# The hand-over between phases: clearing, freeing and reusing the phase semaphores

A Trainium2 kernel in raw Bass, reviewed for correctness before it was run.

## The reference

~~~python
import numpy as np
import jax
import jax.numpy as jnp
def _softmax(x, axis=-1):
    return jax.nn.softmax(x, axis=axis)
def _gelu(x):
    return jax.nn.gelu(x, approximate=True)
def _silu(x):
    return jax.nn.silu(x)
def _sigmoid(x):
    return jax.nn.sigmoid(x)
def _layernorm(x, axis=-1, eps=1e-05):
    m = jnp.mean(x, axis=axis, keepdims=True)
    v = jnp.var(x, axis=axis, keepdims=True)
    return (x - m) / jnp.sqrt(v + eps)
def _scatter_add(tgt, idx, src, axis=0):
    return tgt.at[idx].add(src)
def _segment_sum(src, seg, n):
    return jax.ops.segment_sum(src, seg, n)
kernel_name = 'mk_gnn_ffn_d2_gnn_r16_51acbf'
def setup_inputs(seed: int=0):
    np.random.seed(seed)
    _w = jnp.asarray
    def _rec_inputs():
        import jax
        import jax.numpy as jnp
        _gk = jax.random.key(seed)
        x = -0.0002117 + 1 * jax.random.normal(jax.random.fold_in(_gk, 1), (6250, 256), jnp.float32)
        src = jax.random.randint(jax.random.fold_in(_gk, 2), (100000,), 0, 6250, jnp.int32)
        dst = jax.random.randint(jax.random.fold_in(_gk, 3), (100000,), 0, 6250, jnp.int32)
        _o = jnp.argsort(dst, stable=True)
        src = src[_o]
        dst = dst[_o]
        edge_attr_8 = -0.00019784 + 0.999804 * jax.random.normal(jax.random.fold_in(_gk, 12), (100000, 8), jnp.float32)
        edge_type_8 = jax.random.randint(jax.random.fold_in(_gk, 14), (100000,), 0, 8, jnp.int32)
        return (x, src, dst, edge_attr_8, edge_type_8)
    x, src, dst, edge_attr_8, edge_type_8 = _rec_inputs()
    def _L0_gnn_setup():
        import jax, jax.numpy as jnp
        import numpy as np
        N = 6250
        E = 50000
        FEAT = 256
        HEADS = 8
        HEAD_DIM = FEAT // HEADS
        SCALING = HEAD_DIM ** (-0.5)
        key = jax.random.key(seed)
        ks = jax.random.split(key, 8)
        w_scale = (2.0 / (FEAT + FEAT)) ** 0.5
        return {'nfeat': jax.random.normal(ks[0], (N, FEAT), dtype=jnp.float32), 'attn_bias': jax.random.normal(ks[1], (E, HEADS), dtype=jnp.float32), 'Wq': jax.random.normal(ks[2], (FEAT, FEAT), dtype=jnp.float32) * w_scale, 'Wk': jax.random.normal(ks[3], (FEAT, FEAT), dtype=jnp.float32) * w_scale, 'Wv': jax.random.normal(ks[4], (FEAT, FEAT), dtype=jnp.float32) * w_scale, 'Wo': jax.random.normal(ks[5], (FEAT, FEAT), dtype=jnp.float32) * w_scale, 'src': jax.random.randint(ks[6], (E,), 0, N, dtype=jnp.int32), 'dst': jax.random.randint(ks[7], (E,), 0, N, dtype=jnp.int32)}
    _L0_gnn_all = _L0_gnn_setup()
    _L0_gnn_in = {k: v for k, v in _L0_gnn_all.items() if k in ('Wq', 'Wk', 'Wv', 'Wo')}
    del _L0_gnn_all
    def _L0_ffn_setup():
        import jax, jax.numpy as jnp
        import numpy as np
        C = 256
        HID = 1024
        E = 8
        TEMP = 1.0
        key = jax.random.key(seed)
        ks = jax.random.split(key, 7)
        x = jax.random.normal(ks[0], (8, 1024, C), dtype=jnp.float32)
        W1 = jax.random.normal(ks[1], (C, HID), dtype=jnp.float32) * 0.02
        b1 = jnp.zeros((HID,), dtype=jnp.float32)
        Wg = jax.random.normal(ks[2], (HID, E), dtype=jnp.float32) * 0.02
        bg = jnp.zeros((E,), dtype=jnp.float32)
        Wd = jax.random.normal(ks[3], (E, HID, C), dtype=jnp.float32) * 0.02
        bd = jnp.zeros((E, C), dtype=jnp.float32)
        return {'x': x, 'W1': W1, 'b1': b1, 'Wg': Wg, 'bg': bg, 'Wd': Wd, 'bd': bd}
    _L0_ffn_all = _L0_ffn_setup()
    _L0_ffn_in = {k: v for k, v in _L0_ffn_all.items() if k in ('W1', 'b1', 'Wg', 'bg', 'Wd', 'bd')}
    del _L0_ffn_all
    def _L1_gnn_setup():
        import jax, jax.numpy as jnp
        import numpy as np
        N, E, R, H, D = (1875, 18750, 8, 8, 32)
        IN_F = 256
        NEG_SLOPE = 0.2
        key = jax.random.key(seed)
        k = jax.random.split(key, 6)
        x = jax.random.normal(k[0], (N, IN_F), dtype=jnp.float32)
        W = jax.random.normal(k[1], (R, H * D, IN_F), dtype=jnp.float32) * 0.05
        attn_src = jax.random.normal(k[2], (H, D), dtype=jnp.float32) * 0.1
        attn_dst = jax.random.normal(k[3], (H, D), dtype=jnp.float32) * 0.1
        edge_index = jax.random.randint(k[4], (2, E), 0, N, dtype=jnp.int64) if jax.config.read('jax_enable_x64') else jax.random.randint(k[4], (2, E), 0, N, dtype=jnp.int32)
        edge_type = jax.random.randint(k[5], (E,), 0, R, dtype=edge_index.dtype)
        return dict(x=x, W=W, attn_src=attn_src, attn_dst=attn_dst, edge_index=edge_index, edge_type=edge_type)
    _L1_gnn_all = _L1_gnn_setup()
    _L1_gnn_in = {k: v for k, v in _L1_gnn_all.items() if k in ('W', 'attn_src', 'attn_dst')}
    del _L1_gnn_all
    def _L1_ffn_setup():
        import jax, jax.numpy as jnp
        import numpy as np
        NUM_EXPERTS = 8
        TOP_K = 2
        B, S, D = (8, 512, 256)
        def _moe(tokens, router_w, w1, b1, w2, b2):
            N = tokens.shape[0]
            E = router_w.shape[0]
            logits = tokens.astype(jnp.float32) @ router_w.astype(jnp.float32).T
            probs = jax.nn.softmax(logits, axis=-1)
            rw, re = jax.lax.top_k(probs, TOP_K)
            if TOP_K > 1:
                rw = rw / jnp.maximum(rw.sum(-1, keepdims=True), 1e-12)
            rw = rw.astype(tokens.dtype)
            combine = jnp.zeros((N, E), tokens.dtype).at[jnp.arange(N)[:, None], re].set(rw)
            out = tokens
            for e in range(E):
                h = jax.nn.gelu(tokens @ w1[e] + b1[e], approximate=False)
                y = h @ w2[e] + b2[e]
                out = out + combine[:, e:e + 1] * y
            return out
        key = jax.random.key(seed)
        ks = jax.random.split(key, 4)
        scale = 1.0 / np.sqrt(D).astype(np.float32)
        return {'input_embeddings': jax.random.normal(ks[0], (B, S, D), jnp.float32), 'router_w': jax.random.normal(ks[1], (NUM_EXPERTS, D), jnp.float32) * scale, 'w1': jax.random.normal(ks[2], (NUM_EXPERTS, D, D), jnp.float32) * scale, 'b1': jnp.zeros((NUM_EXPERTS, D), jnp.float32), 'w2': jax.random.normal(ks[3], (NUM_EXPERTS, D, D), jnp.float32) * scale, 'b2': jnp.zeros((NUM_EXPERTS, D), jnp.float32)}
    _L1_ffn_all = _L1_ffn_setup()
    _L1_ffn_in = {k: v for k, v in _L1_ffn_all.items() if k in ('router_w', 'w1', 'b1', 'w2', 'b2')}
    del _L1_ffn_all
    return {'x': x, 'src': src, 'dst': dst, 'edge_attr_8': edge_attr_8, 'edge_type_8': edge_type_8, 'L0_gnn_Wq': _L0_gnn_in['Wq'], 'L0_gnn_Wk': _L0_gnn_in['Wk'], 'L0_gnn_Wv': _L0_gnn_in['Wv'], 'L0_gnn_Wo': _L0_gnn_in['Wo'], 'L0_ffn_W1': _L0_ffn_in['W1'], 'L0_ffn_b1': _L0_ffn_in['b1'], 'L0_ffn_Wg': _L0_ffn_in['Wg'], 'L0_ffn_bg': _L0_ffn_in['bg'], 'L0_ffn_Wd': _L0_ffn_in['Wd'], 'L0_ffn_bd': _L0_ffn_in['bd'], 'L1_gnn_W': _L1_gnn_in['W'], 'L1_gnn_attn_src': _L1_gnn_in['attn_src'], 'L1_gnn_attn_dst': _L1_gnn_in['attn_dst'], 'L1_ffn_router_w': _L1_ffn_in['router_w'], 'L1_ffn_w1': _L1_ffn_in['w1'], 'L1_ffn_b1': _L1_ffn_in['b1'], 'L1_ffn_w2': _L1_ffn_in['w2'], 'L1_ffn_b2': _L1_ffn_in['b2']}
def reference(x, src, dst, edge_attr_8, edge_type_8, L0_gnn_Wq, L0_gnn_Wk, L0_gnn_Wv, L0_gnn_Wo, L0_ffn_W1, L0_ffn_b1, L0_ffn_Wg, L0_ffn_bg, L0_ffn_Wd, L0_ffn_bd, L1_gnn_W, L1_gnn_attn_src, L1_gnn_attn_dst, L1_ffn_router_w, L1_ffn_w1, L1_ffn_b1, L1_ffn_w2, L1_ffn_b2):
    import jax
    import jax.numpy as jnp
    def _L0_gnn_ref(nfeat, attn_bias, Wq, Wk, Wv, Wo, src, dst):
        import jax, jax.numpy as jnp
        import numpy as np
        N = 6250
        E = 50000
        FEAT = 256
        HEADS = 8
        HEAD_DIM = FEAT // HEADS
        SCALING = HEAD_DIM ** (-0.5)
        n = nfeat.shape[0]
        q = (nfeat @ Wq.T).reshape(n, HEADS, HEAD_DIM) / SCALING
        k = (nfeat @ Wk.T).reshape(n, HEADS, HEAD_DIM)
        v = (nfeat @ Wv.T).reshape(n, HEADS, HEAD_DIM)
        attn = jnp.einsum('ehd,ehd->eh', k[src], q[dst])
        attn = attn + attn_bias
        m = jax.ops.segment_max(attn, dst, num_segments=n)
        a = jnp.exp(attn - m[dst])
        s = jax.ops.segment_sum(a, dst, num_segments=n)
        a = a / s[dst]
        out = jax.ops.segment_sum(v[src] * a[:, :, None], dst, num_segments=n)
        return out.reshape(n, FEAT) @ Wo.T
    def _L0_ffn_ref(x, W1, b1, Wg, bg, Wd, bd):
        import jax, jax.numpy as jnp
        import numpy as np
        C = 256
        HID = 1024
        E = 8
        TEMP = 1.0
        orig_shape = x.shape
        xf = x.reshape(-1, orig_shape[-1])
        H = jax.nn.gelu(xf @ W1 + b1, approximate=False)
        probs = jax.nn.softmax((H @ Wg + bg) / TEMP, axis=-1)
        assign = jnp.argmax(probs, axis=-1)
        out = jnp.zeros_like(xf)
        for e in range(Wd.shape[0]):
            y = H @ Wd[e] + bd[e]
            sel = (assign == e)[:, None]
            out = out + jnp.where(sel, probs[:, e:e + 1] * y, 0.0)
        return out.reshape(orig_shape)
    def _L1_gnn_ref(x, W, attn_src, attn_dst, edge_index, edge_type):
        import jax, jax.numpy as jnp
        import numpy as np
        N, E, R, H, D = (1875, 18750, 8, 8, 32)
        IN_F = 256
        NEG_SLOPE = 0.2
        n = x.shape[0]
        r = W.shape[0]
        h, d = attn_src.shape
        h_all = jnp.einsum('nf,rof->rno', x, W).reshape(r, n, h, d)
        src, dst = (edge_index[0], edge_index[1])
        h_src = h_all[edge_type, src]
        h_dst = h_all[edge_type, dst]
        scores = jnp.einsum('ehd,hd->eh', h_src, attn_src) + jnp.einsum('ehd,hd->eh', h_dst, attn_dst)
        scores = jnp.where(scores > 0, scores, NEG_SLOPE * scores)
        amax = jnp.maximum(jax.ops.segment_max(scores, dst, num_segments=n), 0.0)
        w = jnp.exp(scores - amax[dst])
        denom = jax.ops.segment_sum(w, dst, num_segments=n) + 1e-12
        w = w / denom[dst]
        msg = h_src * w[..., None]
        out = jax.ops.segment_sum(msg, dst, num_segments=n)
        return out.reshape(n, h * d)
    def _L1_ffn_ref(input_embeddings, router_w, w1, b1, w2, b2):
        import jax, jax.numpy as jnp
        import numpy as np
        NUM_EXPERTS = 8
        TOP_K = 2
        B, S, D = (8, 512, 256)
        def _moe(tokens, router_w, w1, b1, w2, b2):
            N = tokens.shape[0]
            E = router_w.shape[0]
            logits = tokens.astype(jnp.float32) @ router_w.astype(jnp.float32).T
            probs = jax.nn.softmax(logits, axis=-1)
            rw, re = jax.lax.top_k(probs, TOP_K)
            if TOP_K > 1:
                rw = rw / jnp.maximum(rw.sum(-1, keepdims=True), 1e-12)
            rw = rw.astype(tokens.dtype)
            combine = jnp.zeros((N, E), tokens.dtype).at[jnp.arange(N)[:, None], re].set(rw)
            out = tokens
            for e in range(E):
                h = jax.nn.gelu(tokens @ w1[e] + b1[e], approximate=False)
                y = h @ w2[e] + b2[e]
                out = out + combine[:, e:e + 1] * y
            return out
        b, s, d = input_embeddings.shape
        tokens = input_embeddings.reshape(b * s, d)
        return _moe(tokens, router_w, w1, b1, w2, b2).reshape(b, s, d)
    edge_index = jnp.stack([src, dst])
    x = x + _L0_gnn_ref(_layernorm(x, axis=-1), edge_attr_8, L0_gnn_Wq, L0_gnn_Wk, L0_gnn_Wv, L0_gnn_Wo, src, dst)
    x = x + _L0_ffn_ref(_layernorm(x, axis=-1)[None], L0_ffn_W1, L0_ffn_b1, L0_ffn_Wg, L0_ffn_bg, L0_ffn_Wd, L0_ffn_bd)[0]
    x = x + _L1_gnn_ref(_layernorm(x, axis=-1), L1_gnn_W, L1_gnn_attn_src, L1_gnn_attn_dst, edge_index, edge_type_8)
    x = x + _L1_ffn_ref(_layernorm(x, axis=-1)[None], L1_ffn_router_w, L1_ffn_w1, L1_ffn_b1, L1_ffn_w2, L1_ffn_b2)[0]
    return x
_drawn_inputs = setup_inputs
def setup_inputs(seed=0):
    import zlib
    import numpy as np
    out = dict(_drawn_inputs(seed))
    spreads = {'L0_ffn_b1': (0.0, 0.457),
     'L0_ffn_bg': (0.0, 0.376),
     'L0_ffn_bd': (0.0, 0.426),
     'L1_ffn_b1': (0.0, 0.376),
     'L1_ffn_b2': (0.0, 0.1)}
    factors = {'L0_ffn_Wg': 2.697, 'L0_ffn_Wd': 2.888}
    for name, (base, spread) in spreads.items():
        noise = np.random.default_rng([zlib.crc32(name.encode()), seed]).standard_normal(out[name].shape)
        drawn = base * np.exp(spread * noise) if base else spread * noise
        out[name] = jnp.asarray(drawn.astype(out[name].dtype))
    for name, factor in factors.items():
        out[name] = (out[name] * factor).astype(out[name].dtype)
    return out
~~~

## The kernel before

This version passed the check below.

Parts that the change does not touch are left out, as marked.

~~~python
from contextlib import ExitStack
import concourse.bass as bass
from concourse import mybir
ALU = mybir.AluOpType
ACT = mybir.ActivationFunctionType
AX = mybir.AxisListType
F32 = mybir.dt.float32
BF16 = mybir.dt.bfloat16
I32 = mybir.dt.int32
U32 = mybir.dt.uint32
P = 128
N, FEAT, HEADS = 6250, 256, 8
DH = FEAT // HEADS
E = 100000
RELS = 8
EXPERTS = 8
HID = 1024
BLOCKS = -(-N // P)
NPAD = BLOCKS * P
LAST_BLOCK = (N - 1) // P
PAD_NODE = LAST_BLOCK * P + P - 1
TILES = -(-E // P)
WIDE = -(-TILES // 2)
TROWS = 2 * WIDE + 2
IT = 16
PAIRS = IT // 2
CHUNKS = 16
STEPS = -(-2 * (WIDE + LAST_BLOCK) // IT) * IT
ITS = STEPS // IT
SPAD = STEPS + IT
CS = SPAD // CHUNKS
SGROUPS = -(-SPAD // P)
CLEN = CS * P
assert CS * CHUNKS == SPAD
SINGLES = -(-(TILES + LAST_BLOCK) // IT) * IT
SINGLES_PAD = SINGLES + IT
assert -(-SINGLES_PAD // P) == SGROUPS and SINGLES_PAD <= SPAD
BIG = 1e30
SORTED = (NPAD + EXPERTS * (P - 1)) // P
SORTED += SORTED % 2
REGION = NPAD + P
SPARE = EXPERTS * REGION
TOP = 2
CHUNK = 5
SORTED2 = (TOP * NPAD + EXPERTS * (P - 1)) // P
ROW2 = FEAT + 4
QSCALE = float(DH) ** 0.5
LN_EPS = 1e-5
NUMC = FEAT + HEADS
class Shared:
    pass
def new_sem(nc, m, name):
    m.phase_sems.append(nc.alloc_semaphore(name=name))
    return m.phase_sems[-1]
def end_phase(nc, m):
    nc.clear_and_free_semaphores(m.phase_sems)
    m.phase_sems = []
    nc.all_engine_barrier(sem_only=True)
def sems(nc, m, prefix, names):
    return {n: new_sem(nc, m, f"{prefix}_{n}") for n in names.split()}
def hold(eng, m):
    eng.sem_inc(m.passed, 1)
class Link:
    def __init__(self, eng, sem):
        self.eng, self.sem, self.n = eng, sem, 0
    def __call__(self, ins):
        self.n += 1
        ins.then_inc(self.sem, 1)
        self.eng.wait_ge(self.sem, self.n)
def constants(nc, m):
    with ExitStack() as ctx:
        s = sems(nc, m, "const", "raw pool link")
        tmp = ctx.enter_context(nc.sbuf_tensor("const_i", [P, 128], I32))
        hm = ctx.enter_context(nc.sbuf_tensor("const_h", [P, 16], I32))
        hf = ctx.enter_context(nc.sbuf_tensor("const_hf", [P, 16], F32))
        block = ctx.enter_context(nc.Block(no_gpsimd_drain=True))
        @block.gpsimd
        def _(pool):
            link = Link(pool, s["pool"])
            link(pool.memset(m.ident[:, :], 0.0))
            link(pool.affine_select(out=m.ident[:, :], in_=m.ident[:, :], compare_op=ALU.not_equal, fill=1.0,
                                    base=0, pattern=[[-1, 128]], channel_multiplier=1))
            pool.iota(tmp[:, :], pattern=[[1, 128]], base=0, channel_multiplier=0).then_inc(s["raw"], 1)
            pool.iota(hm[:, :], pattern=[[128, 2], [-DH, 8]], base=0, channel_multiplier=1).then_inc(s["raw"], 1)
            pool.memset(m.e_const[:, :], 2.718281828459045)
            pool.memset(m.mhalf[:, :], -0.5)
            link(pool.memset(m.ones_row[:, :], 1.0))
        @block.vector
        def _(dve):
            link = Link(dve, s["link"])
            dve.wait_ge(s["raw"], 2)
            dve.wait_ge(s["pool"], 2)
            dve.tensor_copy(m.iota_f[:, :], tmp[:, :])
            dve.tensor_copy(m.ident_b[:, :], m.ident[:, :])
            dve.tensor_copy(m.row_no[:, :], hm[:, 0:1])
            link(dve.tensor_copy(hf[:, :], hm[:, :]))
            link(dve.tensor_scalar(m.hmask[:, :], hf[:, :], -0.5, None, ALU.is_gt))
            link(dve.tensor_scalar(hf[:, :], hf[:, :], DH - 0.5, None, ALU.is_lt))
            link(dve.tensor_tensor(m.hmask[:, :], m.hmask[:, :], hf[:, :], ALU.mult))
def shared(nc, ctx, m):
    sb = lambda n, sh, dt: ctx.enter_context(nc.sbuf_tensor(n, sh, dt))
    m.phase_sems = []
    m.passed = ctx.enter_context(nc.semaphore("passed"))
    m.ident = sb("ident", [P, P], F32)
    m.ident_b = sb("ident_b", [P, P], BF16)
    m.iota_f = sb("iota_f", [P, P], F32)
    m.ones_row = sb("ones_row", [1, P], F32)
    m.e_const = sb("e_const", [P, HEADS], F32)
    m.mhalf = sb("mhalf", [P, 1], F32)
    m.hmask = sb("hmask", [P, 16], F32)
    m.block_of = sb("block_of", [1, SPAD], I32)
    m.same = sb("same", [P, SPAD], F32)
    m.idx_src = sb("idx_src", [P, SPAD], I32)
    m.dst_in = sb("dst_in", [P, SPAD], F32)
    m.row_no = sb("row_no", [P, 1], F32)
def has(t, count):
    return not isinstance(t, int) or 0 <= t < count
def need(eng, sem, value):
    if not isinstance(value, int) or value > 0:
        eng.wait_ge(sem, value)
def every_period(eng, body, periods):
    for k in range(periods):
        body(k, k % 3, k // 3)
def landed(turn, back):
    return turn + (1 if back else 0)
class LoopLink:
    def __init__(self, eng, sem, it, per):
        self.eng, self.sem, self.it, self.per, self.n = eng, sem, it, per, 0
    def __call__(self, ins):
        self.n += 1
        ins.then_inc(self.sem, 1)
        self.eng.wait_ge(self.sem, self.it * self.per + self.n)
def attention_layer(nc, m, d):
    FLOOR = -1e38
    G = ITS
    PERIODS = G + 2
    RING = 3
    QUADS = IT // 4
    BANKS = 2
    LEAD = 3
    OWN = PAIRS - 1
    SUMS = 2
    ROW = 2 * FEAT + HEADS
    assert PAIRS % BANKS == 0
    with ExitStack() as ctx:
        s = sems(nc, m, "attn", "staged far masks turned turned_sb q_rows product reduced st_turned biased scan rows row_sums rows_l "
                 "cols most neg exp w_turned w_copied rows_f fac_in fac_out fac_less factor rescaled rescale weighted moved sums added "
                 "cleared last_weighted")
        kv_in = [[new_sem(nc, m, f"attn_kv_in{i}_{q}") for q in range(QUADS)] for i in range(RING)]
        runs_in = [new_sem(nc, m, f"attn_runs_in{i}") for i in range(RING)]
        sb = lambda nm, sh, dt: ctx.enter_context(nc.sbuf_tensor(f"attn_{nm}", sh, dt))
        KV = sb("KV", [P, RING * IT, ROW], F32)
        stage = sb("stage", [P, RING * IT], I32)
        OHB = sb("OHB", [P, IT, P], BF16)
        far = sb("far", [P, 4, P], F32)
        OHT = sb("OHT", [P, IT, P], F32)
        ST = sb("ST", [P, HEADS * IT], F32)
        A = sb("A", [P, P], F32)
        B = sb("B", [P, P], F32)
        EX = sb("EX", [P, P], F32)
        runs = sb("runs", [P, RING, 3 * P], F32)
        bias = sb("bias", [P, RING, P], F32)
        lw = sb("lw", [1, RING, HEADS * IT + 1], F32)
        lb = sb("lb", [1, RING, HEADS, IT], F32)
        carry = sb("carry", [1, HEADS, IT], F32)
        ahead = sb("ahead", [1, HEADS * IT], F32)
        back = sb("back", [1, HEADS * IT + 1], F32)
        fac = sb("fac", [1, 4, HEADS], F32)
        FAC = sb("FAC", [P, HEADS], F32)
        TP = [ctx.enter_context(nc.psum_tensor(f"attn_TP{i}", [P, 1024], BF16)) for i in range(2)]
        QP = [ctx.enter_context(nc.psum_tensor(f"attn_QP{i}", [P, 2 * FEAT], F32)) for i in range(BANKS)]
        CH = ctx.enter_context(nc.psum_tensor("attn_CH", [P, 512], F32))
        SP = [ctx.enter_context(nc.psum_tensor(f"attn_SP{i}", [P, 512], F32)) for i in range(SUMS)]
        WB = ctx.enter_context(nc.psum_tensor("attn_WB", [P, 512], F32))
        T, W = CH[:, 0:P], WB[:, 0:P]
        weights = W.rearrange("p (h s) -> p s h", s=IT)
        row_f, row_l = CH[0:1, 2 * P:3 * P], CH[0:1, 3 * P:4 * P]
        col_f, col_l, pfac = CH[:, P:P + 1], CH[:, P + 1:P + 2], CH[:, 2 * P:2 * P + HEADS]
        query = lambda blk: m.node[:, bass.ds(blk * NUMC + NUMC, FEAT)]
        def blocks_of(g, engine):
            return nc.values_load_multi_w_load_instructions(m.block_of[0:1, bass.ds(g * PAIRS, PAIRS)], engines=[engine], min_val=0,
                                                            max_val=LAST_BLOCK, skip_runtime_bounds_check_because="each is a pair's "
                                                            "block number")[1]
        with nc.Block(no_gpsimd_drain=True) as block:
            @block.sync
            def _(sp):
                def body(k, i, turn):
                    if has(k, G):
                        need(sp, s["rows_f"], (k - RING + 1) * 3)
                        sp.dma_start(runs[:, i, :],
                                     d["runs"][bass.ds(k * IT, IT), :].unsqueeze(0).to_broadcast([HEADS, IT, 3 * P])).then_inc(runs_in[i], 16)
                        sp.dma_start(bias[:, i, :],
                                     d["bias"][bass.ds(k * IT, IT), :].rearrange("s (h e) -> h s e", e=P)).then_inc(runs_in[i], 16)
                        line = lambda j: d["links"][j * SGROUPS:(j + 1) * SGROUPS, :].rearrange("k p -> (k p)")[
                            bass.ds(k * IT, IT)].rearrange("(o s) -> o s", o=1)
                        every_head = lambda row: row[:, 0:IT - 1].unsqueeze(1).to_broadcast([1, HEADS, IT - 1])
                        sp.dma_start(lw[0:1, i, 0:HEADS * IT].rearrange("o (h s) -> o h s", s=IT)[:, :, 1:IT], every_head(line(0))
                                     ).then_inc(runs_in[i], 16)
                        sp.dma_start(lw[0:1, i, HEADS * IT:HEADS * IT + 1], line(0)[:, IT - 1:IT]).then_inc(runs_in[i], 16)
                        sp.dma_start(lb[0:1, i, :, 0:IT - 1], every_head(line(1))).then_inc(runs_in[i], 16)
                sp.wait_ge(s["cleared"], 1)
                every_period(sp, body, PERIODS)
            @block.gpsimd
            def _(pool):
                def body(k, i, turn):
                    if has(k, G):
                        pool.wait_ge(s["staged"], k + 1)
                        for u in range(IT):
                            if u % 2 == 0:
                                need(pool, s["sums"], (k - RING) * PAIRS + (u // 2 + 1))
                            pool.indirect_dma_start(out=KV[:, i * IT + u, 0:2 * FEAT], out_offset=None, in_=d["kv_tab"][:, :],
                                                    in_offset=bass.IndirectOffsetOnAxis(ap=stage[:, i * IT + u:i * IT + u + 1], axis=0)
                                                    ).then_inc(kv_in[i][u // 4], 16)
                every_period(pool, body, PERIODS)
            @block.scalar
            def _(act):
                def restage(k, i):
                    if has(k, G):
                        act.copy(stage[:, i * IT:(i + 1) * IT], m.idx_src[:, bass.ds(k * IT, IT)]).then_inc(s["staged"], 1)
                def to_sbuf(k, q):
                    if has(k, G):
                        need(act, s["q_rows"], (k - 1) * PAIRS + (2 * q + 2))
                        act.wait_ge(s["turned"], k * QUADS + (q + 1))
                        act.copy(OHT[:, 4 * q:4 * q + 4, :].rearrange("p a b -> p (a b)"), TP[q % 2][:, 0:512]).then_inc(s["turned_sb"], 1)
                def move_masks(k, i, q):
                    if has(k, G):
                        act.wait_ge(s["reduced"], k * PAIRS + (2 * q + 2))
                        act.copy(KV[:, i * IT + 4 * q:i * IT + 4 * q + 4, 0:P], OHB[:, 4 * q:4 * q + 4, :]).then_inc(s["moved"], 1)
                def weigh_last(c, j):
                    if has(c, G):
                        for u in (IT - 2, IT - 1):
                            at = j * IT + u
                            for h in range(HEADS):
                                mm = act.activation(KV[:, at, FEAT + h * DH:FEAT + (h + 1) * DH],
                                                    KV[:, at, FEAT + h * DH:FEAT + (h + 1) * DH], ACT.Identity,
                                                    scale=KV[:, at, 2 * FEAT + h:2 * FEAT + h + 1])
                        mm.then_inc(s["last_weighted"], 1)
                def distances(k, q):
                    if has(k, G):
                        need(act, s["masks"], k * QUADS + q)
                        for n in range(4):
                            act.activation(far[:, n, :], m.iota_f[:, :], ACT.Abs, scale=-1.0,
                                           bias=m.dst_in[:, bass.ds(k * IT + 4 * q + n, 1)]).then_inc(s["far"], 1)
                def masks(k, q):
                    if has(k, G):
                        need(act, s["moved"], (k - 1) * QUADS + (q + 1))
                        need(act, s["turned"], (k - 1) * QUADS + (q + 1))
                        act.wait_ge(s["far"], k * IT + (4 * q + 4))
                        act.activation(OHB[:, 4 * q:4 * q + 4, :], far[:, :, :], ACT.Relu, scale=-1.0, bias=1.0).then_inc(s["masks"], 1)
                def body(k, i, turn):
                    g, j = k - 1, (i + 2) % 3
                    to_sbuf(k, 2)
                    if has(g, G):
                        for q in range(QUADS):
                            act.wait_ge(kv_in[j][q], landed(turn, j != 2) * (16 * 4))
                    restage(k + 2, j)
                    distances(k, 3)
                    move_masks(k, i, 0)
# ... lines 259 to 293 left out
            def _(pe):
# ... lines 295 to 301 left out
                def dst_rows(k, i, blks, v):
                    if has(k, G) and v < PAIRS:
                        pe.wait_ge(s["turned_sb"], k * QUADS + (v // 2 + 1))
                        need(pe, s["product"], k * PAIRS + (v + 1 - BANKS))
                        for u in (2 * v, 2 * v + 1):
                            mm = pe.matmul(QP[v % BANKS][:, (u % 2) * FEAT:(u % 2 + 1) * FEAT], OHT[:, u, :], query(blks[v]),
                                           start=True, stop=True)
                        mm.then_inc(s["q_rows"], 1)
                def sum_pair(c, j, v):
# ... lines 311 to 322 left out
                def body(k, i, turn):
# ... lines 324 to 327 left out
                    if has(g, G):
                        pe.wait_ge(s["reduced"], (g + 1) * PAIRS)
                        need(pe, s["rescaled"], g)
                        pe.matmul(T, ST[:, :], m.ident[:, :], start=True, stop=False).then_inc(s["st_turned"], 1)
                        pe.wait_ge(runs_in[j], landed(turn, j != 2) * (16 * 5))
                        pe.matmul(T, m.ident[:, :], bias[:, j, :], start=False, stop=True).then_inc(s["biased"], 1)
                    dst_rows(k, i, to, 1)
                    sum_pair(c, n, 0)
# ... lines 336 to 365 left out
                    if has(g, G):
                        pe.wait_ge(s["fac_less"], g + 1)
                        pe.wait_ge(s["w_copied"], g + 1)
                        pe.matmul(pfac, KV[0:1, j * IT, 0:P], fac[0:1, 3, :], start=True, stop=True).then_inc(s["factor"], 1)
                for q in range(2):
                    turn_masks(0, q)
# ... lines 372 to 516 left out
def norm_front(nc, m, ctx, name, tiles, banks=2, rows=2):
    f = Shared()
    f.s = sems(nc, m, name, "stats mv eps rstd normed turned yT")
    sb = lambda nm, sh, dt: ctx.enter_context(nc.sbuf_tensor(f"{name}_{nm}", sh, dt))
# ... lines 521 to 526 left out
    T = [ctx.enter_context(nc.psum_tensor(f"{name}_T{i}", [P, 512], F32)) for i in range(banks)]
# ... lines 528 to 556 left out
def project_with_tables(nc, m, d):
    with ExitStack() as ctx:
# ... lines 559 to 563 left out
        sb = lambda nm, sh, dt: ctx.enter_context(nc.sbuf_tensor(f"qkv_{nm}", sh, dt))
        f = norm_front(nc, m, ctx, "qkv", BLOCKS)
        W = sb("W", [P, 2, 3 * FEAT], F32)
        X = sb("X", [P, 2, FEAT], F32)
        KV = sb("KV", [P, 2, 2 * FEAT], F32)
        Q = [ctx.enter_context(nc.psum_tensor(f"qkv_Q{i}", [P, 512], F32)) for i in range(2)]
        KVP = [ctx.enter_context(nc.psum_tensor(f"qkv_KV{i}", [P, 512], F32)) for i in range(2)]
        LEAD = 5
        FULL = SGROUPS - 1
        left = SPAD - FULL * P
        pb = lambda nm, sh, dt: ctx.enter_context(nc.sbuf_tensor(f"prep_{nm}", sh, dt))
# ... lines 575 to 602 left out
        pt = ctx.enter_context(nc.psum_tensor("prep_pt", [P, 2, 512], F32))
        flat = d["dst_steps"].rearrange("o n -> (o n)")
        steps = d["jf"].rearrange("k p -> (k p)")
        iterations = range(-LEAD, BLOCKS + 1)
        with nc.Block(no_gpsimd_drain=True) as block:
            @block.sync
            def _(sp):
# ... lines 610 to 823 left out
            def _(pe):
# ... lines 825 to 829 left out
                def tables(t):
                    if t == -3:
                        pe.wait_ge(p["ends"], 1)
                        pe.matmul(pt[:, 0, 0:WIDE], m.ones_row[0:1, :], last_f[0:1, :], start=True, stop=True).then_inc(p["ends"], 1)
                    if t == 4:
                        pe.wait_ge(p["bsel"], 1)
# ... lines 836 to 880 left out
def attend_and_route(nc, m, d):
    KC = HID // P
    with ExitStack() as ctx:
# ... lines 884 to 887 left out
        ROWS = 10
        LAG = 3 + BLOCKS % 2
        BOTH = 2 * EXPERTS
        sb = lambda nm, sh, dt: ctx.enter_context(nc.sbuf_tensor(f"gate_{nm}", sh, dt))
# ... lines 892 to 921 left out
        X = sb("X", [P, 2, FEAT], F32)
        O = sb("O", [P, 2, FEAT], F32)
        OT = sb("OT", [P, 2, FEAT], F32)
        HT = m.sd[:, 0:2 * HID].rearrange("p (i c) -> p i c", c=HID)
        r = sb("r", [P, 2, HEADS], F32)
        most = sb("most", [P, 1], F32)
        LS = sb("LS", [P, 2, EXPERTS], F32)
        logits = sb("logits", [P, EXPERTS], F32)
        TO = ctx.enter_context(nc.psum_tensor("gate_TO", [P, 512], F32))
        OUT = ctx.enter_context(nc.psum_tensor("gate_OUT", [P, 512], F32))
        LG = ctx.enter_context(nc.psum_tensor("gate_LG", [P, 512], F32))
        CNT = ctx.enter_context(nc.psum_tensor("gate_CNT", [P, 512], F32))
        within, total = CNT[:, 0:BOTH], CNT[:, BOTH:2 * BOTH]
        HB = [ctx.enter_context(nc.psum_tensor(f"gate_HB{i}", [P, 512], F32)) for i in range(2)]
        LOADS = 5
        LEAD = 6
        node = lambda t, a, b: m.node[:, bass.ds(t * NUMC + a, b - a)]
        def written_out(body):
            for t in range(-LEAD, BLOCKS + LAG):
                body(t, t % 2)
        with nc.Block(no_gpsimd_drain=True) as block:
            @block.sync
            def _(sp):
# ... lines 945 to 1013 left out
            def _(pe):
                pe.wait_ge(s["wo"], 32)
                def body(t, i):
# ... lines 1017 to 1030 left out
                    if n % 2 == 0 and has(n, BLOCKS):
                        pe.wait_ge(s["edges"], 2)
                        pe.wait_ge(s["share"], (n // 2 + 1) * 8)
                        need(pe, s["place"], n // 2 * 6)
                        pe.matmul(within, before[:, :], hot[:, :], start=True, stop=True)
                        pe.matmul(total, ones[:, :], hot[:, :], start=True, stop=True).then_inc(s["counted"], 1)
                    n = t + 4
                    if has(n, BLOCKS):
# ... lines 1039 to 1205 left out
def hidden_features(pe, s, yT, W1, HB, turned, t):
    KC = HID // P
# ... lines 1208 to 1216 left out
def expert_of_sorted(nc, m, d):
    KC = HID // P
    with ExitStack() as ctx:
# ... lines 1220 to 1222 left out
        sb = lambda nm, sh, dt: ctx.enter_context(nc.sbuf_tensor(f"exp_{nm}", sh, dt))
        W1, b1, Wd = m.W1, m.b1, m.Wd
        bd = sb("bd", [P, EXPERTS * FEAT], F32)
        Y = sb("Y", [P, 2, FEAT], F32)
        YT = sb("YT", [P, 2, FEAT], F32)
        HT = sb("HT", [P, 2, HID], F32)
        R = sb("R", [P, 2, FEAT], F32)
        T = [ctx.enter_context(nc.psum_tensor(f"exp_T{i}", [P, 512], F32)) for i in range(2)]
        HB = [ctx.enter_context(nc.psum_tensor(f"exp_HB{i}", [P, 512], F32)) for i in range(2)]
        RB = [ctx.enter_context(nc.psum_tensor(f"exp_RB{i}", [P, 512], F32)) for i in range(2)]
        LEAD = 4
        with nc.Block(no_gpsimd_drain=True) as block:
            @block.sync
            def _(sp):
# ... lines 1237 to 1307 left out
def project_relations(nc, m, d):
    RH = RELS * HEADS
    with ExitStack() as ctx:
# ... lines 1311 to 1317 left out
        sb = lambda nm, sh, dt: ctx.enter_context(nc.sbuf_tensor(f"pr_{nm}", sh, dt))
        f = norm_front(nc, m, ctx, "pr", BLOCKS, banks=1)
        WX = m.WX
        WN = sb("WN", [P, 2, RELS * FEAT], F32)
        heads = sb("heads", [P, 4], F32)
        AB = sb("AB", [P, 2, 2 * HEADS], F32)
        fold = lambda h, r: SP_[h][:, r * 2 * HEADS:(r + 1) * 2 * HEADS]
        R = sb("R", [P, 2, FEAT], F32)
        row_of = sb("row_of", [P, 2], I32)
        H = sb("H", [P, 2, RELS * NUMC], F32)
        HP = [ctx.enter_context(nc.psum_tensor(f"pr_H{i}", [P, 512], F32)) for i in range(4)]
        SP_ = [ctx.enter_context(nc.psum_tensor(f"pr_S{i}", [P, 512], F32)) for i in range(2)]
# ... lines 1330 to 1332 left out
        LEAD = 7
        FULL = SGROUPS - 1
        left = SINGLES_PAD - FULL * P
        HALF = TILES // 2
        MASKS = 8
        pb = lambda nm, sh, dt: ctx.enter_context(nc.sbuf_tensor(f"one_{nm}", sh, dt))
# ... lines 1339 to 1366 left out
        pt = ctx.enter_context(nc.psum_tensor("one_pt", [P, 512], F32))
        flat = d["dst_steps"].rearrange("o n -> (o n)")
        steps = d["jf"].rearrange("k p -> (k p)")
        iterations = range(-LEAD, BLOCKS + 1)
        with nc.Block(no_gpsimd_drain=True) as block:
            @block.sync
            def _(sp):
# ... lines 1374 to 1655 left out
            def _(pe):
# ... lines 1657 to 1690 left out
                def tables(t):
                    if t == -5:
                        pe.wait_ge(p["ends"], 1)
                        pe.matmul(pt[:, 0:HALF], m.ones_row[0:1, :], last_f[0:1, 0:HALF], start=True, stop=True).then_inc(p["ends"], 1)
                    if t == -3:
                        pe.wait_ge(p["ends_sb"], 1)
                        pe.matmul(pt[:, 0:HALF], m.ones_row[0:1, :], last_f[0:1, HALF:TILES], start=True, stop=True).then_inc(p["ends"], 1)
                    if t == 4:
                        pe.wait_ge(p["bsel"], 1)
# ... lines 1700 to 1726 left out
def relational_layer(nc, m, d):
    RH = RELS * HEADS
    NEG_SLOPE = 0.2
    FLOOR = 0.0
    G = SINGLES // IT
    PERIODS = G + 2
    RING = 3
    QUADS = IT // 4
    SUMS = 4
    LEAD = 3
    with ExitStack() as ctx:
# ... lines 1738 to 1742 left out
        sb = lambda nm, sh, dt: ctx.enter_context(nc.sbuf_tensor(f"rel_{nm}", sh, dt))
        rel_of = sb("of", [P, SINGLES_PAD * RELS], BF16)
        V = sb("V", [P, RING * IT, NUMC], F32)
        stage = sb("stage", [P, RING * IT], I32)
        OH = sb("OH", [P, RING * IT, P], F32)
        far = sb("far", [P, 4, P], F32)
        OHT = sb("OHT", [P, 2, IT, P], F32)
        prod = sb("prod", [P, 8 * RH], F32)
        ST = sb("ST", [P, IT * HEADS], F32)
        S1 = sb("S1", [P, IT * HEADS], F32)
        SG = sb("SG", [P, HEADS * IT], F32)
        A = sb("A", [P, P], F32)
        B = sb("B", [P, P], F32)
        EX = sb("EX", [P, P], F32)
# ... lines 1757 to 1763 left out
        FAC = sb("FAC", [P, HEADS], F32)
        QP = [ctx.enter_context(nc.psum_tensor(f"rel_QP{i}", [P, 8 * RH], F32)) for i in range(2)]
        CH = ctx.enter_context(nc.psum_tensor("rel_CH", [P, 512], F32))
        SP = [ctx.enter_context(nc.psum_tensor(f"rel_SP{i}", [P, 512], F32)) for i in range(SUMS)]
        WB = ctx.enter_context(nc.psum_tensor("rel_WB", [P, 512], F32))
        T, W = CH[:, 0:P], WB[:, 0:P]
# ... lines 1770 to 1773 left out
        def blocks_of(g, engine):
            return nc.values_load_multi_w_load_instructions(m.block_of[0:1, bass.ds(g * IT, IT)], engines=[engine], min_val=0,
                                                            max_val=LAST_BLOCK, skip_runtime_bounds_check_because="each is a step's "
                                                            "block number")[1]
        with nc.Block(no_gpsimd_drain=True) as block:
            @block.sync
            def _(sp):
# ... lines 1781 to 1882 left out
            def _(pe):
                def dst_rows(k, blks, q):
                    if has(k, G):
# ... lines 1886 to 1888 left out
                        for u in range(4 * q, 4 * q + 4):
                            mm = pe.matmul(QP[q // 2][:, (u % 8) * RH:(u % 8 + 1) * RH], OHT[:, k % 2, u, :],
                                           m.sd[:, bass.ds(blks[u] * RH, RH)], start=True, stop=True)
                        mm.then_inc(s["q_rows"], 1)
                def sum_pair(c, j, v):
                    if has(c, G):
# ... lines 1895 to 1897 left out
                        for u in (2 * v, 2 * v + 1):
                            need(pe, s["added"], c * IT + (u + 1 - SUMS))
                            pe.matmul(SP[(c * IT + u) % SUMS][:, 0:NUMC], OH[:, j * IT + u, :], V[:, j * IT + u, :],
                                      start=True, stop=True).then_inc(s["sums"], 1)
                def body(k, i, turn):
                    g, j = k - 1, (i + 2) % 3
# ... lines 1904 to 1933 left out
                    if has(g, G):
                        pe.wait_ge(s["fac_less"], g + 1)
                        pe.wait_ge(s["masks"], g * QUADS + 1)
                        pe.wait_ge(s["w_copied"], g + 1)
                        pe.matmul(pfac, OH[0:1, j * IT, :], fac[0:1, 3, :], start=True, stop=True).then_inc(s["factor"], 1)
                    sum_pair(c, n, 7)
                every_period(pe, body, PERIODS)
# ... lines 1941 to 2065 left out
def route_top2(nc, m, d):
# ... lines 2067 to 2069 left out
    NORM, COUNT, ROUTE = 6, 7, 11
    ROUTED, SCATTER = 19, 16
    with ExitStack() as ctx:
# ... lines 2073 to 2076 left out
        sb = lambda nm, sh, dt: ctx.enter_context(nc.sbuf_tensor(f"route_{nm}", sh, dt))
        ps = lambda nm: ctx.enter_context(nc.psum_tensor(f"route_{nm}", [P, 512], F32))
        inv = sb("inv", [P, BLOCKS, HEADS], F32)
        X = sb("X", [P, XR, FEAT], F32)
# ... lines 2081 to 2086 left out
        YT = sb("YT", [P, 2, FEAT], F32)
# ... lines 2088 to 2105 left out
        Z = sb("Z", [P, 2 * EXPERTS, ROW2], F32)
# ... lines 2107 to 2114 left out
        T = [ps(f"T{i}") for i in range(2)]
        LG = [ps(f"LG{i}") for i in range(2)]
        CNT = ps("CNT")
# ... lines 2118 to 2121 left out
        assert (turns[-1] - ROUTE) // CHUNK >= CHUNKS2 - 1
        with nc.Block(no_gpsimd_drain=True) as block:
            @block.sync
            def _(sp):
# ... lines 2126 to 2212 left out
            def _(pe):
# ... lines 2214 to 2223 left out
                def count(c):
                    if has(c, CHUNKS2):
                        n = size(c)
                        pe.wait_ge(s["choice"], c * ROUTED + 12)
                        pe.matmul(CNT[:, 0:(n + 1) * EXPERTS], before[:, :], both[:, 0:n + 1, :].rearrange("p b e -> p (b e)"),
                                  start=True, stop=False)
                        for k in range(1, n + 1):
                            mm = pe.matmul(CNT[:, k * EXPERTS:(n + 1) * EXPERTS], ones[:, :],
# ... lines 2232 to 2392 left out
def experts_of_pairs(nc, m, d):
    BATCH, YR, RR = 12, 8, 8
    KB = FEAT // P
    WROW = KB * FEAT + KB
    with ExitStack() as ctx:
# ... lines 2398 to 2400 left out
        sb = lambda nm, sh, dt: ctx.enter_context(nc.sbuf_tensor(f"pair_{nm}", sh, dt))
        ps = lambda nm: ctx.enter_context(nc.psum_tensor(f"pair_{nm}", [P, 512], F32))
        Y = sb("Y", [P, YR, ROW2], F32)
        YT = sb("YT", [P, 2, FEAT], F32)
        own = sb("own", [P, 2, WROW], F32)
        HT = sb("HT", [P, 2, FEAT], F32)
        R = sb("R", [P, RR, FEAT], F32)
# ... lines 2408 to 2412 left out
        T = [ps(f"T{i}") for i in range(2)]
        HB = [ps(f"HB{i}") for i in range(2)]
        RB = [ps(f"RB{i}") for i in range(2)]
        with nc.Block(no_gpsimd_drain=True) as block:
            def experts_of(k, engine):
                n = min(BATCH, SORTED2 - k)
# ... lines 2419 to 2529 left out
def mix_top2(nc, m, d):
    YR = 8
    with ExitStack() as ctx:
        s = sems(nc, m, "mix", "mixed stored")
        y_in = [new_sem(nc, m, f"mix_y_in{i}") for i in range(YR)]
        Y = ctx.enter_context(nc.sbuf_tensor("mix_Y", [P, YR, TOP * FEAT], F32))
        node = lambda b: m.node[:, b * NUMC:b * NUMC + FEAT]
        rows = d["y_out"].rearrange("(n k) c -> n (k c)", k=TOP)
        with nc.Block(no_gpsimd_drain=True) as block:
            @block.sync
            def _(sp):
# ... lines 2541 to 2557 left out
def program(nc, d):
    with ExitStack() as ctx:
# ... lines 2560 to 2563 left out
        m.node = ctx.enter_context(nc.sbuf_tensor("node", [P, (BLOCKS + 1) * NUMC], F32))
# ... lines 2565 to 2568 left out
        with ExitStack() as routes:
            sb = lambda nm, sh, dt: routes.enter_context(nc.sbuf_tensor(nm, sh, dt))
# ... lines 2571 to 2577 left out
            with ExitStack() as relations:
                m.WX = relations.enter_context(nc.sbuf_tensor("WX", [P, 2, RELS * FEAT + 2 * RELS * HEADS], F32))
                with ExitStack() as experts:
                    sb = lambda nm, sh, dt: experts.enter_context(nc.sbuf_tensor(nm, sh, dt))
# ... lines 2582 to 2592 left out
        with ExitStack() as pairs:
            sb = lambda nm, sh, dt: pairs.enter_context(nc.sbuf_tensor(nm, sh, dt))
# ... lines 2595 to 2609 left out
LAYOUT = {
# ... lines 2611 to 2630 left out
SCRATCH = {
# ... lines 2632 to 2647 left out
OUTS = {"out": ((NPAD, FEAT), F32)}
def kernel(**inputs):
# ... lines 2650 to 2668 left out
    dram = {k: nc.dram_tensor(f"in_{k}", a.shape, _mybir.dt.from_np(a.dtype), kind="ExternalInput").ap()
            for k, a in arrays.items()}
    for k, (shape, dt) in SCRATCH.items():
        dram[k] = nc.dram_tensor(k, shape, dt, kind="Internal").ap()
    for k, (shape, dt) in OUTS.items():
        dram[k] = nc.dram_tensor(k, shape, dt, kind="ExternalOutput").ap()
# ... lines 2675 to 2678 left out
~~~

## The change

The kernel runs as a chain of phases. Each phase allocates its own semaphores through `new_sem`, and every phase but the last gives them back in `end_phase`, so that the next phase starts with zeroed counters within the core's supply. This version shortens the hand-over: `end_phase` clears and frees the semaphores and goes straight on to the next phase. It relies on the join at the end of each phase's `Block` to have brought the engines together, which saves one all-engine synchronisation per phase.

~~~diff
--- before.py
+++ after.py
@@ -54,9 +54,8 @@
     return m.phase_sems[-1]
 def end_phase(nc, m):
     nc.clear_and_free_semaphores(m.phase_sems)
     m.phase_sems = []
-    nc.all_engine_barrier(sem_only=True)
 def sems(nc, m, prefix, names):
     return {n: new_sem(nc, m, f"{prefix}_{n}") for n in names.split()}
 def hold(eng, m):
     eng.sem_inc(m.passed, 1)
~~~

## The check

The check is the build for the chip, then a run in the instruction-level simulator with its race detector on. The run must end, and the outputs must be finite and agree with the reference within bounds. The ways it can end:

A. it passes
B. a data race: two accesses to the same memory (SBUF, PSUM or DRAM) that nothing orders, a PSUM bank conflict among them
C. a semaphore race: a wait that different increments can meet, or an increment or clear that is not ordered with a wait and can change what the wait sees
D. deadlock or hang: instructions wait on each other for ever, whether the build finds the cycle, the simulator stops, or the run times out
E. NaN or inf turns up in an output or on the way
F. wrong values: finite, but they differ from the reference by more than the check allows
G. a read of memory that was never written or still holds another tile's data, or an access out of bounds
H. the build refuses the kernel: no space, an operand or instruction that the hardware rules do not allow, or a check of the builder such as low-precision accumulation
I. the chip stops the program with an error

## The review, before the run

The change removes `nc.all_engine_barrier(sem_only=True)` from `end_phase`. Nothing inside any phase body changes, so the question is what ordered the clear against the next phase.

**Clear against the old phase.** In the version that passed, the clear already came first in `end_phase`. The waits in the phase's body and whatever closes the `Block` must therefore together have ordered every old wait and increment before the clear. That still holds.

**Clear against the new phase (least trusted).** The Trainium skill's architecture page says that each engine has its own instruction stream and that engines meet only through semaphores. A clear is an instruction in some engine's stream. The deleted barrier was the visible line telling the other engines that it was done. After the change they can leave the old `Block` and enter the next while the clear is pending. No entry barrier is visible at `with nc.Block(no_gpsimd_drain=True)`, and branching into a block need not synchronise.

**Are the same semaphores reused?** `m.phase_sems = []` follows the free, and the next `sems(...)` call allocates again. A core has 256 semaphores. Attention alone takes 33 named ones, 12 in `kv_in` and 3 in `runs_in`, 48 in all, and there are about ten phases. Reuse is the purpose of freeing. If the allocator hands back the just-freed numbers, the next phase uses exactly those being cleared. If it rotated through unused numbers, adjacent phases might miss each other.

**What goes wrong, with numbers.**
- Stale value: after `constants`, `const_raw` holds 2, `const_pool` 3 (three `link` calls) and `const_link` 4. A new semaphore on such a number can satisfy `pe.wait_ge(p["ends"], 1)` before any producer has run.
- Larger leftovers: attention leaves counts such as `sums` at G * PAIRS. In the next phase `pe.wait_ge(s["wo"], 32)` could pass on such a value before the weights land.
- Lost increment: in attention, ScalarE's `restage` increments `staged` and GpSimd waits for `s["staged"], k + 1`. A clear landing after the first increment erases it, and GpSimd then waits for a count that arrives late or never. The same applies to early DMAs with `.then_inc(..., 16)`.

In practice the clear is short and a DMA takes about 2 µs, so values may come out right by timing. The race detector does not accept timing. It sees a clear that is unordered with a wait and an increment on the same number.

**Could something else close it?** `m.passed` is incremented by `hold`, but no visible line waits on it between phases, and it says nothing about the clear. Waits inside the new phase on the reused numbers cannot help, because they use the very semaphores in doubt. The engine that clears is safe against itself through program order; the other four are not.

**Found safe.**
- SBUF and PSUM reuse across phases: the old phase's accesses are ordered by the waits in its body and the `Block` join, which are untouched. A data race would be secondary, through a wait passing on a stale count.
- Counts inside each phase: unchanged, and correct when semaphores start at zero.
- PSUM banks, shapes, dtypes and numerics: unchanged.
- Build: one barrier fewer adds no operand or space demand.
- The last phase: no later phase reuses its semaphores.

A hang or data race is possible as a consequence, but the unordered clear comes first, probably at the first hand-over out of `constants`. A pass needs either a barrier in the clear call or at `Block` entry, or an allocator that does not reuse the numbers soon. No visible line shows any of these.

Chances: A 0.12, B 0.05, C 0.75, D 0.04, E 0.01, F 0.01, G 0.01, H 0.005, I 0.005.

Forecast: C

## The result

The version failed with a semaphore race.

~~~text
SemaphoreRace: SP (I-102) increments semaphore 101:qkv_w from 0 to 16 but is not ordered after Pool (I-96), which cleared it: on hardware the increment may land before that and be discarded.
~~~

## The repair

A later version passed the same check. Against the failing version:

~~~diff
--- before.py
+++ after.py
@@ -44,22 +44,24 @@
 CHUNK = 5
 SORTED2 = (TOP * NPAD + EXPERTS * (P - 1)) // P
 ROW2 = FEAT + 4
 QSCALE = float(DH) ** 0.5
 LN_EPS = 1e-5
 NUMC = FEAT + HEADS
 class Shared:
     pass
 def new_sem(nc, m, name):
-    m.phase_sems.append(nc.alloc_semaphore(name=name))
+    number = next(n for n in nc.free_semaphores if n not in m.resting)
+    m.phase_sems.append(nc.alloc_semaphore(name=name, num=number))
     return m.phase_sems[-1]
 def end_phase(nc, m):
     nc.clear_and_free_semaphores(m.phase_sems)
+    m.resting = {sem.num for sem in m.phase_sems}
     m.phase_sems = []
 def sems(nc, m, prefix, names):
     return {n: new_sem(nc, m, f"{prefix}_{n}") for n in names.split()}
 def hold(eng, m):
     eng.sem_inc(m.passed, 1)
 class Link:
     def __init__(self, eng, sem):
         self.eng, self.sem, self.n = eng, sem, 0
     def __call__(self, ins):
@@ -92,19 +94,19 @@
             dve.tensor_copy(m.iota_f[:, :], tmp[:, :])
             dve.tensor_copy(m.ident_b[:, :], m.ident[:, :])
             dve.tensor_copy(m.row_no[:, :], hm[:, 0:1])
             link(dve.tensor_copy(hf[:, :], hm[:, :]))
             link(dve.tensor_scalar(m.hmask[:, :], hf[:, :], -0.5, None, ALU.is_gt))
             link(dve.tensor_scalar(hf[:, :], hf[:, :], DH - 0.5, None, ALU.is_lt))
             link(dve.tensor_tensor(m.hmask[:, :], m.hmask[:, :], hf[:, :], ALU.mult))
 def shared(nc, ctx, m):
     sb = lambda n, sh, dt: ctx.enter_context(nc.sbuf_tensor(n, sh, dt))
-    m.phase_sems = []
+    m.phase_sems, m.resting = [], set()
     m.passed = ctx.enter_context(nc.semaphore("passed"))
     m.ident = sb("ident", [P, P], F32)
     m.ident_b = sb("ident_b", [P, P], BF16)
     m.iota_f = sb("iota_f", [P, P], F32)
     m.ones_row = sb("ones_row", [1, P], F32)
     m.e_const = sb("e_const", [P, HEADS], F32)
     m.mhalf = sb("mhalf", [P, 1], F32)
     m.hmask = sb("hmask", [P, 16], F32)
     m.block_of = sb("block_of", [1, SPAD], I32)
~~~

## Which parts matter

Each of these was run through the same check:

- only the part of the repair at lines 57 to 57 (from `m.phase_sems = []`) of the failing version: failed with a semaphore race, as before
- only the part of the repair at lines 101 to 101 (from `m.phase_sems = []`) of the failing version: failed with a semaphore race, as before
- the repair without its part at lines 53 to 53 (from `m.phase_sems.append(nc.alloc_semaphore(name=name))`) of the failing version: failed with a semaphore race, as before
- the repair without its part at lines 57 to 57 (from `m.phase_sems = []`) of the failing version: failed with a semaphore race, as before

## Why

`end_phase` runs `nc.clear_and_free_semaphores(m.phase_sems)` and then `m.phase_sems = []`. The line deleted after them, `nc.all_engine_barrier(sem_only=True)`, was the only visible thing that held the other engines until the clear had taken effect. The free returns the semaphore numbers, and the next phase's `sems(...)` calls take them again through `new_sem`.

The tool's message, read with the code, gives this order of events (the message itself names only the clear I-96 and the increment I-102):

1. A phase ends and its engines leave the `Block`.
2. Pool executes the clear, I-96, on semaphore 101.
3. The next owner of number 101 is `qkv_w`. The prefix `qkv` also names the tensors of `project_with_tables`.
4. SP executes I-102, which raises 101 from 0 to 16.

I-96 and I-102 are in different instruction streams. SP needs nothing from Pool between leaving the old block and I-102, so no chain of semaphore events puts Pool's clear before SP's increment.

In the simulated run the clear had already acted, since the value went "from 0 to 16". The detector objects to the missing order, not to a wrong value in that run. If the increment came first, the clear would wipe it out, and a wait that counts on those 16 would not be met; the wait itself is not printed.

The repair does not bring the barrier back. It keeps adjacent phases off each other's numbers:

- `m.resting = {sem.num for sem in m.phase_sems}` records the numbers that were just cleared.
- `number = next(n for n in nc.free_semaphores if n not in m.resting)`, with `num=number`, skips them for the whole next phase.
- `m.phase_sems, m.resting = [], set()` supplies the empty set that the first phase needs.

A number cleared at the end of phase k therefore comes back in phase k+2 at the earliest. By then Pool has gone past its clear, through phase k+1 and into the join at the end of that phase's block. An engine that leaves this join is ordered after the clear.

The runs of parts agree with this. Without the line-53 part the set is recorded but never consulted, and the race is as before. Without the line-57 part the set stays empty, and the race is as before. Line 57 alone and line 101 alone also leave it as before. Choosing the number and recording the set are thus both needed.

The repair without its line-101 part was not run. From the code, the first `new_sem` would read `m.resting` before anything had set it, so that line makes the repair run and is not itself the ordering.

This is a cure and not a way of silencing the check. No engine touches a number whose clear is not ordered before it, and the same detector passed the repaired version. The barrier is also a known cure, because the version that had it passed.

Some points stay open. The code of `Block` and of `clear_and_free_semaphores` is not printed, so the order given by the join in the next phase is inferred from the passing run. The order of phases in `program` is left out. The low instruction numbers fit the hand-over out of `constants` but do not prove it. The message names one semaphore, and whether later hand-overs would race too was not separately run.

## On a chip

Yes, it could do harm: the tool message says that on hardware the increment may land before the clear and be discarded, and a consumer whose wait counts on that increment could then wait for ever. The Trainium skill's architecture page supports the lack of order, since engines run their own streams and synchronise only through semaphores. How often the clear would lose on a real chip is not shown.

## The review in hindsight

The forecast was right. The deciding step was to ask what orders the clear "against the new phase", separately from the old one, and to see that the clear belongs to one engine's stream. The review also named the remedy that the repair uses, "an allocator that does not reuse the numbers soon".

Its list of what goes wrong was not ranked. It put stale counts first, while the message reports an increment from 0, which is the "Lost increment" case that it listed last.

One reassurance was too easy: "In practice the clear is short and a DMA takes about 2 µs". The skill's DMA page says that for a DMA issued from SP or ACT on k engines, the sequencer writes the remaining 16 − k at once, before any data lands. When k is below 16, part of the increment can reach the semaphore early and be lost. The review did not rely on this to forecast a pass.

## What to carry to other kernels

When a barrier after a semaphore clear is removed, find which engine executes the clear and what every other engine must wait for before it first increments or waits on the same number. A join before the clear can order the old uses; it does not order the new ones. Here a barrier after the clear passed, and so did keeping freed numbers out of use for a full phase; with the second form, check that the phase in between ends in a join that the clearing engine reaches after its clear and that every later user of the number waits for. Recording the numbers is not enough unless the allocator consults the record, as the runs of single parts show.
